# Expert-FFN slot pipeline: Vector-engine turn order, weight prefetch distance and release of the second-layer PSUM banks

A Trainium2 kernel in raw Bass, reviewed for correctness before it was run.

## The reference

~~~python
import numpy as np
import jax
import jax.numpy as jnp
def _softmax(x, axis=-1):
    return jax.nn.softmax(x, axis=axis)
def _gelu(x):
    return jax.nn.gelu(x, approximate=True)
def _silu(x):
    return jax.nn.silu(x)
def _sigmoid(x):
    return jax.nn.sigmoid(x)
def _layernorm(x, axis=-1, eps=1e-05):
    m = jnp.mean(x, axis=axis, keepdims=True)
    v = jnp.var(x, axis=axis, keepdims=True)
    return (x - m) / jnp.sqrt(v + eps)
def _scatter_add(tgt, idx, src, axis=0):
    return tgt.at[idx].add(src)
def _segment_sum(src, seg, n):
    return jax.ops.segment_sum(src, seg, n)
kernel_name = 'mk_audio_tower_d1_tok_audfeat512_r4_606d0a'
def setup_inputs(seed: int=0):
    np.random.seed(seed)
    _w = jnp.asarray
    def _rec_inputs():
        import jax
        import jax.numpy as jnp
        _rk = jax.random.key(seed)
        x = -3.53888e-05 + 1.00021 * jax.random.normal(jax.random.fold_in(_rk, 1), (16, 750, 23), jnp.float32)
        return x
    x = _rec_inputs()
    def _L0_tok_setup():
        import jax, jax.numpy as jnp
        import numpy as np
        CONTEXT = 5
        DILATION = 1
        BN_EPS = 1e-05
        def _tdnn_forward(x, W, b, gamma, beta):
            B, T, D = x.shape
            L = T - (CONTEXT - 1) * DILATION
            frames = jnp.stack([jax.lax.dynamic_slice_in_dim(x, k * DILATION, L, axis=1) for k in range(CONTEXT)], axis=2)
            patches = frames.reshape(B, L, CONTEXT * D)
            y = jnp.einsum('blf,of->blo', patches, W) + b
            y = jax.nn.relu(y)
            mean = jnp.mean(y, axis=(0, 1))
            var = jnp.var(y, axis=(0, 1))
            y = (y - mean) * jax.lax.rsqrt(var + BN_EPS) * gamma + beta
            return y
        key = jax.random.key(seed)
        k1, k2, k3 = jax.random.split(key, 3)
        B, T, D, O = (64, 1024, 23, 128)
        x = jax.random.normal(k1, (B, T, D), dtype=jnp.float32)
        fan_in = D * CONTEXT
        bound = 1.0 / np.sqrt(fan_in)
        W = jax.random.uniform(k2, (O, fan_in), dtype=jnp.float32, minval=-bound, maxval=bound)
        b = jax.random.uniform(k3, (O,), dtype=jnp.float32, minval=-bound, maxval=bound)
        gamma = jnp.ones((O,), dtype=jnp.float32)
        beta = jnp.zeros((O,), dtype=jnp.float32)
        return {'x': x, 'W': W, 'b': b, 'gamma': gamma, 'beta': beta}
    _L0_tok_all = _L0_tok_setup()
    _L0_tok_in = {k: v for k, v in _L0_tok_all.items() if k in ('W', 'b', 'gamma', 'beta')}
    del _L0_tok_all
    def _L0_attn_setup():
        import jax, jax.numpy as jnp
        import numpy as np
        N_HEAD = 8
        def _split_heads(x, n_head):
            b, s, c = x.shape
            return x.reshape(b, s, n_head, c // n_head).transpose(0, 2, 1, 3)
        key = jax.random.key(seed)
        ks = jax.random.split(key, 5)
        D = 128
        q = jax.random.normal(ks[0], (2, 1024, D), dtype=jnp.float32)
        s = 0.02
        Wq = jax.random.normal(ks[1], (D, D), dtype=jnp.float32) * s
        Wk = jax.random.normal(ks[2], (D, D), dtype=jnp.float32) * s
        Wv = jax.random.normal(ks[3], (D, D), dtype=jnp.float32) * s
        Wo = jax.random.normal(ks[4], (D, D), dtype=jnp.float32) * s
        z = jnp.zeros((D,), dtype=jnp.float32)
        return {'q': q, 'Wq': Wq, 'bq': z, 'Wk': Wk, 'bk': z, 'Wv': Wv, 'bv': z, 'Wo': Wo, 'bo': z}
    _L0_attn_all = _L0_attn_setup()
    _L0_attn_in = {k: v for k, v in _L0_attn_all.items() if k in ('Wq', 'bq', 'Wk', 'bk', 'Wv', 'bv', 'Wo', 'bo')}
    del _L0_attn_all
    def _L0_ffn_setup():
        import jax, jax.numpy as jnp
        import numpy as np
        B, S, D = (8, 1024, 128)
        H = 512
        O = 128
        E = 8
        TOP_K = 1
        key = jax.random.key(seed)
        ks = jax.random.split(key, 8)
        sc = 0.02
        return {'x': jax.random.normal(ks[0], (B, S, D), dtype=jnp.float32), 'Wr': jax.random.normal(ks[1], (D, E), dtype=jnp.float32) * sc, 'br': jnp.zeros((E,), dtype=jnp.float32), 'W1': jax.random.normal(ks[2], (E, D, H), dtype=jnp.float32) * sc, 'b1': jnp.zeros((E, H), dtype=jnp.float32), 'W2': jax.random.normal(ks[3], (E, H, O), dtype=jnp.float32) * sc, 'b2': jnp.zeros((E, O), dtype=jnp.float32)}
    _L0_ffn_all = _L0_ffn_setup()
    _L0_ffn_in = {k: v for k, v in _L0_ffn_all.items() if k in ('Wr', 'br', 'W1', 'b1', 'W2', 'b2')}
    del _L0_ffn_all
    return {'x': x, 'L0_tok_W': _L0_tok_in['W'], 'L0_tok_b': _L0_tok_in['b'], 'L0_tok_gamma': _L0_tok_in['gamma'], 'L0_tok_beta': _L0_tok_in['beta'], 'L0_attn_Wq': _L0_attn_in['Wq'], 'L0_attn_bq': _L0_attn_in['bq'], 'L0_attn_Wk': _L0_attn_in['Wk'], 'L0_attn_bk': _L0_attn_in['bk'], 'L0_attn_Wv': _L0_attn_in['Wv'], 'L0_attn_bv': _L0_attn_in['bv'], 'L0_attn_Wo': _L0_attn_in['Wo'], 'L0_attn_bo': _L0_attn_in['bo'], 'L0_ffn_Wr': _L0_ffn_in['Wr'], 'L0_ffn_br': _L0_ffn_in['br'], 'L0_ffn_W1': _L0_ffn_in['W1'], 'L0_ffn_b1': _L0_ffn_in['b1'], 'L0_ffn_W2': _L0_ffn_in['W2'], 'L0_ffn_b2': _L0_ffn_in['b2']}
def reference(x, L0_tok_W, L0_tok_b, L0_tok_gamma, L0_tok_beta, L0_attn_Wq, L0_attn_bq, L0_attn_Wk, L0_attn_bk, L0_attn_Wv, L0_attn_bv, L0_attn_Wo, L0_attn_bo, L0_ffn_Wr, L0_ffn_br, L0_ffn_W1, L0_ffn_b1, L0_ffn_W2, L0_ffn_b2):
    import jax
    import jax.numpy as jnp
    def _L0_tok_ref(x, W, b, gamma, beta):
        import jax, jax.numpy as jnp
        import numpy as np
        CONTEXT = 5
        DILATION = 1
        BN_EPS = 1e-05
        def _tdnn_forward(x, W, b, gamma, beta):
            B, T, D = x.shape
            L = T - (CONTEXT - 1) * DILATION
            frames = jnp.stack([jax.lax.dynamic_slice_in_dim(x, k * DILATION, L, axis=1) for k in range(CONTEXT)], axis=2)
            patches = frames.reshape(B, L, CONTEXT * D)
            y = jnp.einsum('blf,of->blo', patches, W) + b
            y = jax.nn.relu(y)
            mean = jnp.mean(y, axis=(0, 1))
            var = jnp.var(y, axis=(0, 1))
            y = (y - mean) * jax.lax.rsqrt(var + BN_EPS) * gamma + beta
            return y
        return _tdnn_forward(x, W, b, gamma, beta)
    def _L0_attn_ref(q, Wq, bq, Wk, bk, Wv, bv, Wo, bo):
        import jax, jax.numpy as jnp
        import numpy as np
        N_HEAD = 8
        def _split_heads(x, n_head):
            b, s, c = x.shape
            return x.reshape(b, s, n_head, c // n_head).transpose(0, 2, 1, 3)
        qp = _split_heads(q @ Wq.T + bq, N_HEAD)
        kp = _split_heads(q @ Wk.T + bk, N_HEAD)
        vp = _split_heads(q @ Wv.T + bv, N_HEAD)
        dh = qp.shape[-1]
        scale = 1.0 / jnp.sqrt(jnp.asarray(dh, dtype=qp.dtype))
        scores = jnp.einsum('bhqd,bhkd->bhqk', qp, kp) * scale
        probs = jax.nn.softmax(scores, axis=-1)
        attn = jnp.einsum('bhqk,bhkd->bhqd', probs, vp)
        b, h, s, _ = attn.shape
        merged = attn.transpose(0, 2, 1, 3).reshape(b, s, h * dh)
        return merged @ Wo.T + bo
    def _L0_ffn_ref(x, Wr, br, W1, b1, W2, b2):
        import jax, jax.numpy as jnp
        import numpy as np
        B, S, D = (8, 1024, 128)
        H = 512
        O = 128
        E = 8
        TOP_K = 1
        b, s, d = x.shape
        xf = x.reshape(-1, d)
        router_logits = xf @ Wr + br
        topk_logits, topk_idx = jax.lax.top_k(router_logits, TOP_K)
        topk_gates = jax.nn.softmax(topk_logits, axis=1)
        out = jnp.zeros((xf.shape[0], O), dtype=x.dtype)
        for k in range(TOP_K):
            idx_k = topk_idx[:, k]
            gate_k = topk_gates[:, k:k + 1]
            for e in range(E):
                h = jax.nn.relu(xf @ W1[e] + b1[e])
                oe = h @ W2[e] + b2[e]
                mask = (idx_k == e)[:, None]
                out = out + jnp.where(mask, gate_k * oe, 0.0)
        return out.reshape(b, s, O)
    h = _L0_tok_ref(x, L0_tok_W, L0_tok_b, L0_tok_gamma, L0_tok_beta)
    h = h + _L0_attn_ref(_layernorm(h, axis=-1), L0_attn_Wq, L0_attn_bq, L0_attn_Wk, L0_attn_bk, L0_attn_Wv, L0_attn_bv, L0_attn_Wo, L0_attn_bo)
    h = h + _L0_ffn_ref(_layernorm(h, axis=-1), L0_ffn_Wr, L0_ffn_br, L0_ffn_W1, L0_ffn_b1, L0_ffn_W2, L0_ffn_b2)
    return h
_drawn_inputs = setup_inputs
def setup_inputs(seed=0):
    import zlib
    import numpy as np
    out = dict(_drawn_inputs(seed))
    spreads = {'L0_tok_gamma': (1.0, 0.2),
     'L0_tok_beta': (0.0, 0.1),
     'L0_attn_bq': (0.0, 0.8),
     'L0_attn_bk': (0.0, 0.8),
     'L0_attn_bv': (0.0, 0.342),
     'L0_attn_bo': (0.0, 0.1),
     'L0_ffn_br': (0.0, 0.1),
     'L0_ffn_b1': (0.0, 0.285),
     'L0_ffn_b2': (0.0, 0.1)}
    factors = {'L0_attn_Wq': 8.0, 'L0_attn_Wk': 8.0, 'L0_attn_Wv': 6.776}
    for name, (base, spread) in spreads.items():
        noise = np.random.default_rng([zlib.crc32(name.encode()), seed]).standard_normal(out[name].shape)
        drawn = base * np.exp(spread * noise) if base else spread * noise
        out[name] = jnp.asarray(drawn.astype(out[name].dtype))
    for name, factor in factors.items():
        out[name] = (out[name] * factor).astype(out[name].dtype)
    return out
~~~

## The kernel before

This version passed the check below.

Parts that the change does not touch are left out, as marked.

~~~python
import concourse.bass as bass
from concourse import mybir
from contextlib import ExitStack
def audio_tower(
    nc: bass.Bass,
    x_t: bass.AP,
    tok_w: bass.AP,
    tok_b: bass.AP,
    gamma: bass.AP,
    beta: bass.AP,
    wq: bass.AP,
    bq: bass.AP,
    wk: bass.AP,
    bk: bass.AP,
    wv: bass.AP,
    bv: bass.AP,
    wo: bass.AP,
    bo: bass.AP,
    wr: bass.AP,
    br: bass.AP,
    w1: bass.AP,
    b1: bass.AP,
# ... lines 23 to 25 left out
):
# ... lines 27 to 29 left out
    ALU = mybir.AluOpType
    ACT = mybir.ActivationFunctionType
    AX = mybir.AxisListType
    FEAT, B, T = x_t.shape
    TAPS, D = tok_w.shape
    CONTEXT = TAPS // FEAT
    L = T - CONTEXT + 1
    HALF = L // 2
    H = 8
    DH = D // H
    NT = -(-L // D)
    LP = NT * D
    LAST = L - (NT - 1) * D
    GH = 4
    E, _, HID = w1.shape
    JH = HID // D
    EPS = 1e-5
    SCALE = DH ** -0.5
    NTOK = B * L
    CAP = (-(-NTOK // D) + 1) * D
    DEAD = E * CAP
    SLOTS = (NTOK + E * (D - 1)) // D + 1
    ROUND = 6
    FAR = 1 << 20
    ROW = 2 * D + 4
    ID, GATE = 2 * D, 2 * D + 1
    Q_PARTS = (0, 0, 1, 1, 0, 2)
    K_PARTS = (0, 1, 0, 1, 2, 0)
    KR = len(Q_PARTS) * DH
    KM = KR + 2
    STEPS = H * 2 * NT
    PASS = NT * GH
    GROUPS = STEPS // GH
    WEIGH_AT = (8, 10, 12, 14, 16, 18, 20, 22, 24, 26, 27, 28)
    N_ST, N_MX, N_P = 2, 3, 3
    CH = 2
    NCH = B // CH
    q_dram = nc.dram_tensor("q_parts_dram", (D, 3, L), bf16).ap()
    k_dram = nc.dram_tensor("k_parts_dram", (D, 3, L), bf16).ap()
    rows_dram = nc.dram_tensor("routed_rows_dram", (DEAD + D, ROW), fp32).ap()
    out_rows = out.rearrange("b t d -> (b t) d")
    ctx = ExitStack()
    with ctx:
        def sb(name, shape, dt=fp32):
            return ctx.enter_context(nc.sbuf_tensor(name, shape, dt))
        def sem(name):
            return ctx.enter_context(nc.semaphore(name))
# ... lines 77 to 142 left out
        W_ALL = B1 + JH
        w_sb = seq[:, 0:E * W_ALL].rearrange("p (e n) -> p e n", e=E)
        W_LAST = -(-E * W_ALL // LP)
# ... lines 146 to 150 left out
        tiles, cum, skip_e, zero_e = (sb(n, [1, E]) for n in ("tiles", "cum", "skip_e", "zero_e"))
        slot_f = k_part[0:1, :, :].rearrange("p a t -> p (a t)").bitcast(fp32)[:, 0:SLOTS * E]\
            .rearrange("p (s e) -> p s e", e=E)
        beyond = q_part[0:1, :, :].rearrange("p a t -> p (a t)").bitcast(fp32)[:, 0:SLOTS * E]\
            .rearrange("p (s e) -> p s e", e=E)
        beyond_w = o_un[0:1, :, :].rearrange("p a t -> p (a t)")[:, 0:SLOTS * E].rearrange("p (s e) -> p s e", e=E)
        slot_e, slot_r = sb("slot_e", [1, SLOTS]), sb("slot_r", [1, SLOTS])
        slot_e_i, slot_r_i = sb("slot_e_i", [1, SLOTS], i32), sb("slot_r_i", [1, SLOTS], i32)
        def of_ring(first, n):
            return p_ring[:, first:first + n]
        slot_rows = [of_ring(ROW * n, ROW) for n in range(ROUND)]
        slot_y = [of_ring(ROUND * ROW + D * n, D) for n in range(ROUND)]
# ... lines 163 to 165 left out
        N_W = len(slot_w)
        psum = ctx.enter_context(nc.psum_tensor("psum", [128, 8, 512], fp32))
# ... lines 168 to 206 left out
        s_pad = sem("s_pad")
        s_in = [sem(f"s_in{n}") for n in range(ROUND)]
        s_out = [sem(f"s_out{n}") for n in range(ROUND)]
        s_fx = sem("s_fx")
# ... lines 211 to 213 left out
        s_fw = sem("s_fw")
        s_f2 = sem("s_f2")
        s_fb = sem("s_fb")
        s_fy = sem("s_fy")
        s_apart_v = sem("s_apart_v")
        s_apart_p = sem("s_apart_p")
        FIRST_LOOP, LOOP_PAIRS = 1, (B - 3) // 2
        TASKS = (("MAX1", (1,), ()), ("OT0", (8,), (10,)), ("OT1", (12,), (14,)), ("HTOK", (16,), (18,)),
# ... lines 222 to 224 left out
        STAGE = {"V": 1, "MAX1": 0, "OT0": -1, "HTOK": 2, "OT1": -1, "MT": -1, "XNT": 2,
                 "PROJ": -1, "Q": 2, "MAX0": 1, "XN2T": -1, "K": 2, "LOGIT": -1, "RANK": -1}
        def live(i, ahead):
            return not isinstance(i, int) or 0 <= i + ahead < B
        def fills(name, bank):
            return sum(bool(at) for n, *banks in TASKS if n == name for at in
                       (banks if bank is None else banks[bank:bank + 1]))
        def fills_before(i, bank):
            def count(n):
                return sum(fills(name, bank) for name in STAGE if 0 <= n + STAGE[name] < B)
            if isinstance(i, int):
                return sum(count(n) for n in range(-2, i))
            return (i - FIRST_LOOP) * sum(fills(name, bank) for name in STAGE) \
                + sum(count(n) for n in range(-2, FIRST_LOOP))
        def fill(i, task, bank):
            k = 0
            for name, *_ in TASKS:
                if name == task:
                    return fills_before(i, None) + (k + 1 + bank)
                k += fills(name, None) if live(i, STAGE[name]) else 0
        def turn_of(i, task, bank):
            k = 0
            for name, *_ in TASKS:
                if name == task:
                    return fills_before(i, bank) + (k + 1)
                k += fills(name, bank) if live(i, STAGE[name]) else 0
        def run_bodies(engine, body):
            for i in range(-2, FIRST_LOOP):
# ... lines 253 to 256 left out
            for i in range(FIRST_LOOP + 2 * LOOP_PAIRS, B + 1):
                body(i, i % 2)
        def run_slots(engine, ahead, turn):
            for s in range(ROUND):
                turn(s, s, 0)
            rounds = (SLOTS - ahead) // ROUND
            with engine.Fori(1, rounds) as v:
                for u in range(ROUND):
                    turn(v * ROUND + u, u, v)
            for s in range(rounds * ROUND, SLOTS):
                turn(s, s % ROUND, s // ROUND)
        def later(s, n, r, k):
            return s + k, (n + k) % ROUND, r + (n + k) // ROUND
        def wait(engine, semaphore, value):
            if not isinstance(value, int) or value > 0:
                engine.wait_ge(semaphore, value)
        def wait_apart(engine, semaphore, value, counts):
            engine.wait_ge(semaphore, value)
            engine.sem_inc(counts, 1)
        def kn(kt):
            return LAST if kt == NT - 1 else D
        def step_of(s):
            p, kt, j = s // PASS, s % PASS // GH, s % GH
            return p // 2, p % 2, kt, GH * (p // 2) + j, j
        nc.disable_value_cache = True
        block = ctx.enter_context(nc.Block())
        @block.sync
        def _(sp):
# ... lines 285 to 306 left out
            def body(i, par):
                if live(i, 1):
                    wait(sp, s_st, STEPS * i if live(i, -1) else 0)
                    load_group(1 - par, 1)
                if live(i, 0):
                    sp.wait_ge(s_free[0], turn_of(i, "MAX1", 0))
                    for n in range(2):
                        sp.dma_start(q_rows[par][KR + n:KR + n + 1, GH:H, 0:L],
                                     max_rows[1][GH * n:GH * (n + 1), :]).then_inc(s_mrow, 16)
                if isinstance(i, int) and i == W_LAST + 2:
                    sp.wait_ge(s_ln2, W_LAST * 3 + 1)
                    sp.dma_start(w_sb[:, :, W1:W1 + HID], w1.rearrange("e p n -> p e n")).then_inc(s_w, 16)
# ... lines 319 to 343 left out
            def load_slot(s, n, r):
                if not isinstance(r, int) or r > 0:
                    sp.wait_ge(s_out[n], r * 16)
                first = sp.value_load(slot_r_i[0:1, bass.ds(s, 1)], min_val=0, max_val=DEAD)
                sp.dma_start(slot_rows[n][:, :], rows_dram[bass.ds(first, D), :]).then_inc(s_in[n], 16)
            run_slots(sp, 0, load_slot)
            for n in range(ROUND):
                sp.wait_ge(s_out[n], 16 * len(range(n, SLOTS, ROUND)))
        @block.gpsimd
        def _(pool):
# ... lines 354 to 384 left out
            def split(b, full, rest, part, k):
                nc.gpsimd.tensor_tensor(rest[:, :], full[:, :], part[:, 0, :], ALU.subtract).then_inc(s_split, 1)
                wait_apart(pool, s_split, b * 6 + (k + 1), s_apart_p)
                nc.gpsimd.tensor_scalar(part[:, 1, :], rest[:, :], 1.0, None, ALU.mult).then_inc(s_split, 1)
                pool.wait_ge(s_split, b * 6 + (k + 2))
                nc.gpsimd.tensor_tensor(part[:, 2, :], rest[:, :], part[:, 1, :], ALU.subtract).then_inc(s_split, 1)
            def body(i, par):
                if live(i, 2):
# ... lines 393 to 399 left out
                    last.then_inc(s_ln_p, 1)
                    nc.gpsimd.tensor_tensor(seq[:, bass.ds(b * LP, LP)].rearrange("p (t d) -> p t d", t=NT),
                                            h_cur[:, :, :], bo_bc[:, :].unsqueeze(1).to_broadcast([128, NT, D]),
                                            ALU.add).then_inc(s_ln_p, 1)
# ... lines 404 to 420 left out
                if live(i, -1):
                    pool.wait_ge(s_rk, r * 4 + 4)
                    wait_apart(pool, s_rt, r * 10 + 10, s_apart_p)
                    for t in range(NT):
                        pool.indirect_dma_start(
                            out=rows_dram, out_offset=bass.IndirectOffsetOnAxis(ap=pos_i[:, t:t + 1], axis=0),
                            in_=rows[:, t, :], in_offset=None, bounds_check=DEAD - 1, oob_is_err=False)\
                            .then_inc(s_scat, 16)
            run_bodies(pool, body)
            nc.gpsimd.iota(slot_f[:, :, :], [[1, SLOTS], [0, E]], base=0, channel_multiplier=0,
                           allow_small_or_imprecise_dtypes=True).then_inc(s_pool_c, 1)
            pool.wait_ge(s_tab, 2)
            for e in range(E + 1):
                pool.indirect_dma_start(
                    out=rows_dram, out_offset=bass.IndirectOffsetOnAxis(ap=pad_pos_i[:, e:e + 1], axis=0),
                    in_=pad_row[:, :], in_offset=None, bounds_check=DEAD + D - 1, oob_is_err=False)\
                    .then_inc(s_pad, 16)
            def store_slot(s, n, r):
                pool.wait_ge(s_fy, s + 1)
                wait_apart(pool, s_in[n], r * 16 + 16, s_apart_p)
                pool.indirect_dma_start(
                    out=out_rows,
                    out_offset=bass.IndirectOffsetOnAxis(ap=slot_rows[n][:, ID:ID + 1].bitcast(i32), axis=0),
                    in_=slot_y[n][:, :], in_offset=None, bounds_check=NTOK - 1, oob_is_err=False)\
                    .then_inc(s_out[n], 16)
            run_slots(pool, 0, store_slot)
        @block.scalar
        def _(act):
# ... lines 449 to 456 left out
            def normed(b, k):
                last = nc.scalar.activation(h_t[:, HALF * k:HALF * (k + 1)], seq[:, bass.ds(b * LP + HALF * k, HALF)],
                                            ACT.Identity, bias=bn_shift[:, 0:1], scale=bn_scale[:, 0:1])
                if k == 1:
# ... lines 461 to 466 left out
            def max_out(i, b, g, name):
                act.wait_ge(s_misc, fill(i, name, 0))
                wait(act, s_mrow, (b - 1) * 64 + 32 * (g + 1) if not isinstance(b, int) or b > 0 else 0)
                nc.scalar.copy(max_rows[g][:, :], misc_b[0:2 * GH, 0:L]).then_inc(s_free[0], 1)
            def q_or_k(i, name, bank, k):
                full, part, bias, scale = {"Q": (q_full, q_part, bq4, SCALE), "K": (k_full, k_part, bk_sb, 1.0)}[name]
                dst = (full[:, :] if k == 0 else part[:, 0, :])[:, HALF * bank:HALF * (bank + 1)]
                if k == 0:
                    act.wait_ge(s_misc, fill(i, name, bank))
# ... lines 476 to 479 left out
            def body(i, par):
                for s in range(STEPS):
                    if live(i, 0):
                        g, qh, kt, h, j = step_of(s)
                        G = s // GH
# ... lines 485 to 489 left out
                    if s % PASS == 5:
                        b, p = (i, s // PASS - 1) if s >= PASS else (i - 1, 3)
                        if live(i, 0 if s >= PASS else -1):
                            act.wait_ge(s_pv, b * GROUPS + NT * (p + 1))
                            if p < 2 and live(i, -1):
# ... lines 495 to 526 left out
            def relu(s, n):
                act.wait_ge(s_f1, s + 1)
                act.wait_ge(s_fw, s + 1)
                if not isinstance(s, int) or s >= 2:
                    act.wait_ge(s_f2, s - 1)
                for k in range(JH):
                    last = nc.scalar.activation(slot_ht[n % 2][:, D * k:D * (k + 1)],
                                                psum[:, 2 + n % 2, D * k:D * (k + 1)], ACT.Relu,
                                                bias=slot_w[n % N_W][:, B1 + k:B1 + k + 1])
                last.then_inc(s_fr, 1)
            def xt_evac(s, n):
                act.wait_ge(s_fx, s + 1)
                if not isinstance(s, int) or s >= 2:
                    act.wait_ge(s_f1, s - 1)
                nc.scalar.copy(slot_xt[n % 2][:, :], psum[:, n % 2, 0:D]).then_inc(s_fxt, 1)
            def act_turn(s, n, r):
                if not isinstance(s, int) or s + 1 < SLOTS:
                    xt_evac(s + 1, n + 1)
                relu(s, n)
            xt_evac(0, 0)
            run_slots(act, 1, act_turn)
        @block.vector
        def _(dve):
# ... lines 550 to 560 left out
            dve.wait_ge(s_const, 16 * 12)
            nc.vector.tensor_scalar(bq4[:, :], bq_sb[:, :], SCALE, None, ALU.mult).then_inc(s_vec_c, 1)
            for n in range(2 * B):
                dve.wait_ge(s_tok_y, n + 1)
# ... lines 565 to 569 left out
            dve.wait_ge(s_tok_st, 2 * B + 1)
            nc.vector.tensor_scalar(bn_var[:, :], bn_mv[:, 1:2], EPS, None, ALU.add).then_inc(s_tok_st, 1)
            dve.wait_ge(s_bn_pow, 1)
            nc.vector.tensor_tensor(bn_scale[:, :], bn_rstd[:, :], gamma_sb[:, :], ALU.mult).then_inc(s_tok_st, 1)
# ... lines 574 to 578 left out
            def layer_stats(b, k, tiles_of, st, mean_var, out_var, counter):
# ... lines 580 to 584 left out
                elif k < 5:
# ... lines 586 to 589 left out
                    if k == 4:
                        last.then_inc(counter, 1)
                else:
                    dve.wait_ge(counter, b * 3 + 2)
                    nc.vector.tensor_scalar(out_var[:, :], mean_var[:, :, 1], EPS, None, ALU.add)\
                      .then_inc(counter, 1)
            def maxima(b, g):
# ... lines 597 to 607 left out
            def normalise(i, r, c, bank, k):
                o = misc[bank][:, 0:3 * D].rearrange("p (n c) -> p n c", c=32)
                n = 2 * c + bank
                if k == 0:
                    dve.wait_ge(s_misc, fill(i, f"OT{c}", bank))
                    nc.vector.reciprocal(r_den[:, n, :], o[:, :, DH]).then_inc(s_den, 1)
                else:
                    dve.wait_ge(s_den, r * 4 + (n + 1))
                    nc.vector.tensor_tensor(
# ... lines 617 to 626 left out
            def residual(i, r, k):
# ... lines 628 to 631 left out
                nc.vector.tensor_tensor(
                    rows[:, 3 * k:3 * (k + 1), 0:D], misc[k][:, 0:3 * D].rearrange("p (t d) -> p t d", t=3),
                    seq[:, bass.ds(r * LP + 3 * D * k, 3 * D)].rearrange("p (t d) -> p t d", t=3), ALU.add)\
                    .then_inc(s_free[k], 1)
            def per(a):
                return a[:, :].unsqueeze(2).to_broadcast([128, NT, E])
            def router(i, r, k):
                if k == 0:
# ... lines 640 to 667 left out
                elif k == 8:
                    dve.wait_ge(s_gate, r + 1)
                    nc.vector.reciprocal(g_inv[:, :], g_exp[:, :]).then_inc(s_rt, 1)
                else:
                    dve.wait_ge(s_rt, r * 10 + 8)
                    nc.vector.tensor_tensor(rows[:, :, GATE], g_exp[:, :], g_inv[:, :], ALU.mult).then_inc(s_rt, 1)
            def ranks(i, r, k):
# ... lines 675 to 691 left out
                elif k == 4:
                    dve.wait_ge(s_rk, r * 4 + 3)
                    nc.vector.tensor_tensor(pos_i[:, :], pos[:, :], far[:, :], ALU.add).then_inc(s_rk, 1)
                else:
                    dve.wait_ge(s_rk, r * 4 + 1)
                    nc.vector.tensor_scalar(tok_id[:, :], tok_id[:, :], float(L), None, ALU.add).then_inc(s_rt, 1)
            def body(i, par):
                for s in range(STEPS):
                    if live(i, 1):
                        dve.wait_ge(s_mx, (i + 1) * STEPS + (s + 1))
                        nc.vector.tensor_reduce(half_max[:, s:s + 1], mx_bank[s % N_MX][:, 0:HALF], AX.X, ALU.max)\
                          .then_inc(s_red, 1)
                        if s % 48 == 47:
                            maxima(i + 1, s // 48)
                    if 9 <= s < 17 and live(i, -1):
                        normalise(i, i - 1, (s - 9) // 4, (s - 9) % 4 // 2, (s - 9) % 2)
                    if 20 <= s < 26 and live(i, 2):
                        if s == 20:
                            for bank in range(2):
                                dve.wait_ge(s_free[bank], turn_of(i, "HTOK", bank))
                        layer_stats(i + 2, s - 20, h_cur, stats, mv, var_eps, s_ln)
                    if s in (26, 27) and live(i, 1):
                        bias_values(i, par, s - 26)
                    if s in (36, 39) and live(i, -1):
                        residual(i, i - 1, s // 39)
                    if 40 <= s < 46 and live(i, -1):
                        if s == 40:
                            for bank in range(2):
                                dve.wait_ge(s_free[bank], turn_of(i, "PROJ", bank))
                        layer_stats(i - 1, s - 40, rows, stats2, mv2, var_eps2, s_ln2)
                    if 68 <= s < 76 and live(i, -1):
                        router(i, i - 1, s - 68)
                    if 80 <= s < 82 and live(i, -1):
                        router(i, i - 1, s - 72)
                    if 82 <= s < 88 and live(i, -1):
                        ranks(i, i - 1, s - 82)
            run_bodies(dve, body)
            dve.wait_ge(s_pool_c, 3)
            nc.vector.tensor_scalar(pad_pos[:, 0:E], next_row[:, :], lane[:, 0:1], None, ALU.add)
            nc.vector.tensor_scalar(pad_pos[:, E:E + 1], lane[:, :], float(DEAD), None, ALU.add).then_inc(s_tab, 1)
            dve.wait_ge(s_tab, 1)
            nc.vector.tensor_copy(pad_pos_i[:, :], pad_pos[:, :]).then_inc(s_tab, 1)
            nc.vector.tensor_tensor(count1[:, :], next_row[0:1, :], region[0:1, :], ALU.subtract).then_inc(s_tab, 1)
            dve.wait_ge(s_tab, 3)
            nc.vector.tensor_scalar(tiles_f[:, :], count1[:, :], 1.0 / D, (D - 1) / D - (D - 1) / (2 * D),
                                    ALU.mult, ALU.add).then_inc(s_tab, 1)
            dve.wait_ge(s_tab, 4)
            nc.vector.tensor_copy(tiles_i[:, :], tiles_f[:, :]).then_inc(s_tab, 1)
            dve.wait_ge(s_tab, 5)
            nc.vector.tensor_copy(tiles[:, :], tiles_i[:, :]).then_inc(s_tab, 1)
            dve.wait_ge(s_tab, 6)
            nc.vector.tensor_tensor_scan(cum[:, :], tiles[:, :], zero_e[:, :], 0.0, ALU.add, ALU.add)
            nc.vector.tensor_scalar(skip_e[:, :], tiles[:, :], -float(D), float(CAP), ALU.mult, ALU.add)\
              .then_inc(s_tab, 1)
            dve.wait_ge(s_tab, 7)
            bc = lambda a: a[:, :].unsqueeze(1).to_broadcast([1, SLOTS, E])
            nc.vector.tensor_tensor(beyond[:, :, :], slot_f[:, :, :], bc(cum), ALU.is_ge).then_inc(s_tab, 1)
            dve.wait_ge(s_tab, 8)
            nc.vector.tensor_tensor(beyond_w[:, :, :], beyond[:, :, :], bc(skip_e), ALU.mult)
            nc.vector.reduce_sum(slot_e[:, :], beyond[:, :, :], AX.X).then_inc(s_tab, 1)
            dve.wait_ge(s_tab, 9)
            nc.vector.reduce_sum(slot_r[:, :], beyond_w[:, :, :], AX.X)
            nc.vector.tensor_scalar(slot_e_i[:, :], slot_e[:, :], float(E - 1), None, ALU.min).then_inc(s_tab, 1)
            dve.wait_ge(s_tab, 10)
            nc.vector.scalar_tensor_tensor(slot_r[:, :], slot_f[:, :, 0], float(D), slot_r[:, :], ALU.mult, ALU.add)\
              .then_inc(s_tab, 1)
            dve.wait_ge(s_tab, 11)
            nc.vector.tensor_scalar(slot_r_i[:, :], slot_r[:, :], float(DEAD), None, ALU.min).then_inc(s_tab, 1)
            dve.wait_ge(s_tab, 12)
            dve.wait_ge(s_w, 16 * (E + 3))
            def weights(s, n):
                e = dve.value_load(slot_e_i[0:1, bass.ds(s, 1)], min_val=0, max_val=E - 1)
                if not isinstance(s, int) or s >= N_W:
                    dve.wait_ge(s_f2, s - (N_W - 1))
                nc.vector.tensor_copy(slot_w[n % N_W].unsqueeze(1), w_sb[:, bass.ds(e, 1), :]).then_inc(s_fw, 1)
            def result(s, n, r):
                dve.wait_ge(s_f2, s + 1)
                dve.wait_ge(s_in[n], r * 16 + 16)
                if not isinstance(r, int) or r > 0:
                    dve.wait_ge(s_out[n], r * 16)
                nc.vector.tensor_tensor(slot_y[n][:, :], psum[:, 6 + n % 2, 0:D], slot_w[n % N_W][:, B2:B2 + D],
                                        ALU.add).then_inc(s_fb, 1)
                dve.wait_ge(s_fb, s + 1)
                nc.vector.scalar_tensor_tensor(slot_y[n][:, :], slot_y[n][:, :], slot_rows[n][:, GATE:GATE + 1],
                                               slot_rows[n][:, 0:D], ALU.mult, ALU.add).then_inc(s_fy, 1)
            def dve_turn(s, n, r):
                if not isinstance(s, int) or s + 2 < SLOTS:
                    weights(s + 2, n + 2)
                result(s, n, r)
            weights(0, 0)
            weights(1, 1)
            run_slots(dve, 2, dve_turn)
        @block.tensor
        def _(pe):
            pe.wait_ge(s_tokw, 16 * 2)
            for n in range(2 * B):
                c, b, half = n // (2 * CH), n // 2, n % 2
                if n % (2 * CH) == 0:
                    pe.wait_ge(s_patch[c % N_P], 16 * CONTEXT * (c // N_P + 1))
                if n >= 8:
                    pe.wait_ge(s_tok_y, n - 7)
                nc.tensor.matmul(psum[:, n % 8, 0:HALF], tok_w_sb[:, :],
                                 patches[:, c % N_P, b % CH, half * HALF:(half + 1) * HALF],
                                 start=True, stop=True).then_inc(s_tok, 1)
            pe.wait_ge(s_tok_y, 2 * B)
            pe.wait_ge(s_pool_c, 2)
            pe.wait_ge(s_vec_c, 1)
            pe.wait_ge(s_const, 16 * 12)
            def transposes(bank, src):
                for n in range(3):
                    last = nc.tensor.transpose(misc[bank][:, D * n:D * (n + 1)], src(3 * bank + n), ident[:, :])
                return last
            def task(i, par, name, bank, k, pieces):
                if k == 0:
                    wait(pe, s_free[bank], turn_of(i, name, bank) - 1)
                if name == "V":
                    t = 3 * bank + k
                    last = nc.tensor.matmul(misc[bank][:, D * k:D * (k + 1)], xn_t[:, D * t:D * (t + 1)], wv_sb[:, :],
                                            start=True, stop=True)
                elif name in ("MAX0", "MAX1"):
                    g = int(name[3])
                    pe.wait_ge(s_max, (i + (1 - g)) * 6 + 3 * (g + 1))
                    for t in range(NT):
                        last = nc.tensor.transpose(misc_b[0:2 * GH, D * t:D * (t + 1)],
                                                   max_parts[:, g, t, :, :].rearrange("p a h -> p (a h)"), identb[:, :])
                elif name in ("OT0", "OT1"):
                    pe.wait_ge(s_o, (i - 1) * 4 + 4)
                    t0 = 3 * int(name[2])
                    last = transposes(bank, lambda n: o_un[:, n % 2, D * (t0 + n // 2):D * (t0 + n // 2 + 1)])
                elif name == "HTOK":
                    pe.wait_ge(s_ht, (i + 2) + 1)
                    last = transposes(bank, lambda t: h_t[:, D * t:D * (t + 1)])
                elif name == "MT":
                    pe.wait_ge(s_free[1], turn_of(i, f"OT{bank}", 1))
                    last = transposes(bank, lambda t: merged[:, t, :])
                elif name == "XNT":
                    pe.wait_ge(s_ln_p, (i + 2) * 3 + 2)
                    last = transposes(bank, lambda t: xn[:, t, :])
                elif name == "PROJ":
                    t = 3 * bank + k
                    last = nc.tensor.matmul(misc[bank][:, D * k:D * (k + 1)], merged_t[:, D * t:D * (t + 1)],
                                            wo_sb[:, :], start=True, stop=True)
                elif name in ("Q", "K"):
                    first, n = (0, HALF // 2) if k == 0 else (HALF // 2, HALF - HALF // 2)
                    last = nc.tensor.matmul(misc[bank][:, first:first + n], (wq_sb if name == "Q" else wk_sb)[:, :],
                                            xn_t[:, bank * HALF + first:bank * HALF + first + n],
                                            start=True, stop=True)
                elif name == "XN2T":
                    pe.wait_ge(s_ln2_p, (i - 1) * 2 + 2)
                    last = transposes(bank, lambda t: rows[:, t, D:2 * D])
                elif name == "LOGIT":
                    if k == 0:
                        pe.wait_ge(s_free[1], turn_of(i, "XN2T", 1))
                    for t in range(3 * k, 3 * (k + 1)):
                        last = nc.tensor.matmul(misc[0][:, E * t:E * (t + 1)], xn2_t[:, D * t:D * (t + 1)],
                                                wr_sb[:, :], start=True, stop=True)
                elif bank == 0:
# ... lines 849 to 855 left out
                    last = nc.tensor.matmul(misc[0][:, 0:NT * E], ones_b[:, :], zero_b[:, :], start=False, stop=True)
                else:
                    for t in range(NT):
                        last = nc.tensor.matmul(misc[1][:, 0:E], ones_b[:, :], onehot[:, t, :],
                                                start=t == 0, stop=t == NT - 1)
                if k == pieces - 1:
                    last.then_inc(s_misc, 1)
            def weigh(b, par, G, k):
                p, kt = G // NT, G % NT
                first, n = (0, HALF // 2) if k == 0 else (HALF // 2, HALF - HALF // 2)
                if k == 0:
                    pe.wait_ge(s_exp, b * STEPS + GH * (G + 1))
                    if kt == 0:
                        wait(pe, s_o, b * 4 + p)
                for j in range(GH):
                    last = nc.tensor.matmul(o_bank[32 * j:32 * (j + 1), first:first + n],
                                            values[par][0:kn(kt), kt, GH * (p // 2) + j, :],
                                            probs[0:kn(kt), G % N_P, j, first:first + n],
                                            start=kt == 0 and k == 0, stop=kt == NT - 1, skip_group_check=True)
                if k == 1:
                    last.then_inc(s_pv, 1)
            def body(i, par):
                for s in range(STEPS):
                    if live(i, 0):
                        g, qh, kt, h, j = step_of(s)
                        if s % 48 == 0:
                            pe.wait_ge(s_mrow, i * 64 + 32 * (g + 1))
                        wait(pe, s_exp, i * STEPS + (s + 1 - N_ST))
                        nc.tensor.matmul(st_bank[s % N_ST][0:kn(kt), 0:HALF],
                                         k_rows[par][0:KM, h, D * kt:D * kt + kn(kt)],
                                         q_rows[par][0:KM, h, qh * HALF:(qh + 1) * HALF],
                                         start=True, stop=True).then_inc(s_st, 1)
                    if live(i, 1):
                        b, h, t, half = i + 1, s // 12, s % 12 // 2, s % 2
                        if s % 48 == 0:
                            pe.wait_ge(s_ld[s // 48], b * 192 + 192)
                        wait(pe, s_red, b * STEPS + (s + 1 - N_MX))
                        nc.tensor.matmul(mx_bank[s % N_MX][:, 0:HALF], q_rows[1 - par][0:KR, h, D * t:D * (t + 1)],
                                         k_rows[1 - par][0:KR, h, half * HALF:(half + 1) * HALF],
                                         start=True, stop=True).then_inc(s_mx, 1)
                    for n, after in enumerate(WEIGH_AT):
                        p = (s - after) // PASS
                        if (s - after) % PASS == 0 and live(i, 0 if p >= 0 else -1):
                            weigh(i if p >= 0 else i - 1, par if p >= 0 else 1 - par, p % 4 * NT + n // 2, n % 2)
                    for name, *banks in TASKS:
                        for bank, at in enumerate(banks):
                            if s in at and live(i, STAGE[name]):
                                task(i, par, name, bank, at.index(s), len(at))
            run_bodies(pe, body)
            pe.wait_ge(s_tab, 12)
            def x_t_slot(s, n, r):
                pe.wait_ge(s_in[n], r * 16 + 16)
                if not isinstance(s, int) or s >= 2:
                    pe.wait_ge(s_fxt, s - 1)
                nc.tensor.transpose(psum[:, n % 2, 0:D], slot_rows[n][:, D:2 * D], ident[:, :]).then_inc(s_fx, 1)
            def layer1(s, n):
                pe.wait_ge(s_fw, s + 1)
                pe.wait_ge(s_fxt, s + 1)
                if not isinstance(s, int) or s >= 2:
                    pe.wait_ge(s_fr, s - 1)
                for k in range(JH):
                    last = nc.tensor.matmul(psum[:, 2 + n % 2, D * k:D * (k + 1)],
                                            slot_w[n % N_W][:, W1 + D * k:W1 + D * (k + 1)], slot_xt[n % 2][:, :],
                                            start=True, stop=True)
                last.then_inc(s_f1, 1)
            def layer2(s, n):
                pe.wait_ge(s_fr, s + 1)
                if not isinstance(s, int) or s >= 2:
                    pe.wait_ge(s_fy, s - 1)
                for k in range(JH):
                    last = nc.tensor.matmul(psum[:, 6 + n % 2, 0:D], slot_ht[n % 2][:, D * k:D * (k + 1)],
                                            slot_w[n % N_W][:, W2 + D * k:W2 + D * (k + 1)],
                                            start=k == 0, stop=k == JH - 1)
                last.then_inc(s_f2, 1)
            def pe_turn(s, n, r):
                if not isinstance(s, int) or s + 1 < SLOTS:
                    layer1(s + 1, n + 1)
                if not isinstance(s, int) or s + 2 < SLOTS:
                    x_t_slot(*later(s, n, r, 2))
                layer2(s, n)
            x_t_slot(0, 0, 0)
            layer1(0, 0)
            x_t_slot(1, 1, 0)
            run_slots(pe, 2, pe_turn)
def kernel(**inputs):
    import numpy as np
    import concourse.bacc as bacc
    from concourse.bass_utils import run_bass_kernel_spmd
    def a(name):
        return np.asarray(inputs[name])
    b1 = a("L0_ffn_b1")
    channels, taps = inputs["L0_tok_W"].shape
    arrays = {
        "x_t": a("x").transpose(2, 0, 1),
        "tok_w": a("L0_tok_W").T, "tok_b": a("L0_tok_b"), "gamma": a("L0_tok_gamma"), "beta": a("L0_tok_beta"),
        "wq": a("L0_attn_Wq").T, "bq": a("L0_attn_bq"), "wk": a("L0_attn_Wk").T, "bk": a("L0_attn_bk"),
        "wv": a("L0_attn_Wv").T, "bv": a("L0_attn_bv"), "wo": a("L0_attn_Wo").T, "bo": a("L0_attn_bo"),
        "wr": a("L0_ffn_Wr"), "br": a("L0_ffn_br"), "w1": a("L0_ffn_W1"), "b1": b1.reshape(b1.shape[0], -1, channels).transpose(2, 0, 1),
        "w2": a("L0_ffn_W2"), "b2": a("L0_ffn_b2"),
    }
    arrays = {f"in_{n}_dram": np.ascontiguousarray(v) for n, v in arrays.items()}
    nc = bacc.Bacc("TRN2", target_bir_lowering=False, num_devices=1)
    args = [nc.dram_tensor(n, v.shape, mybir.dt.from_np(v.dtype), kind="ExternalInput").ap()
            for n, v in arrays.items()]
    b, frames, feat = inputs["x"].shape
    shape = (b, frames - taps // feat + 1, channels)
    args.append(nc.dram_tensor("out_dram", shape, mybir.dt.float32, kind="ExternalOutput").ap())
    audio_tower(nc, *args)
    return run_bass_kernel_spmd(nc, [arrays], core_ids=[0]).results[0]["out_dram"]
~~~

## The change

The change reorders the Vector engine's work per expert slot. Each turn evacuates the second-layer result first and then refills the freed weight buffer for slot `s + N_W`, so weights are fetched as far ahead as the ring allows. The refill sits between the bias add and the gated residual, which hides the wait on `s_fb`. The Tensor engine may reuse a second-layer PSUM bank as soon as the bias add has read it (`s_fb`), without waiting for the final slot result (`s_fy`).

~~~diff
--- before.py
+++ after.py
@@ -758,30 +758,29 @@
             dve.wait_ge(s_tab, 11)
             nc.vector.tensor_scalar(slot_r_i[:, :], slot_r[:, :], float(DEAD), None, ALU.min).then_inc(s_tab, 1)
             dve.wait_ge(s_tab, 12)
             dve.wait_ge(s_w, 16 * (E + 3))
-            def weights(s, n):
-                e = dve.value_load(slot_e_i[0:1, bass.ds(s, 1)], min_val=0, max_val=E - 1)
-                if not isinstance(s, int) or s >= N_W:
-                    dve.wait_ge(s_f2, s - (N_W - 1))
+            def expert_of(s):
+                return dve.value_load(slot_e_i[0:1, bass.ds(s, 1)], min_val=0, max_val=E - 1)
+            def weights(e, n):
                 nc.vector.tensor_copy(slot_w[n % N_W].unsqueeze(1), w_sb[:, bass.ds(e, 1), :]).then_inc(s_fw, 1)
-            def result(s, n, r):
-                dve.wait_ge(s_f2, s + 1)
-                dve.wait_ge(s_in[n], r * 16 + 16)
+            def dve_turn(s, n, r):
+                more = not isinstance(s, int) or s + N_W < SLOTS
+                e = expert_of(s + N_W) if more else None
                 if not isinstance(r, int) or r > 0:
                     dve.wait_ge(s_out[n], r * 16)
+                dve.wait_ge(s_f2, s + 1)
                 nc.vector.tensor_tensor(slot_y[n][:, :], psum[:, 6 + n % 2, 0:D], slot_w[n % N_W][:, B2:B2 + D],
                                         ALU.add).then_inc(s_fb, 1)
+                if more:
+                    weights(e, n)
+                dve.wait_ge(s_in[n], r * 16 + 16)
                 dve.wait_ge(s_fb, s + 1)
                 nc.vector.scalar_tensor_tensor(slot_y[n][:, :], slot_y[n][:, :], slot_rows[n][:, GATE:GATE + 1],
                                                slot_rows[n][:, 0:D], ALU.mult, ALU.add).then_inc(s_fy, 1)
-            def dve_turn(s, n, r):
-                if not isinstance(s, int) or s + 2 < SLOTS:
-                    weights(s + 2, n + 2)
-                result(s, n, r)
-            weights(0, 0)
-            weights(1, 1)
-            run_slots(dve, 2, dve_turn)
+            for s in range(N_W):
+                weights(expert_of(s), s)
+            run_slots(dve, N_W, dve_turn)
         @block.tensor
         def _(pe):
             pe.wait_ge(s_tokw, 16 * 2)
             for n in range(2 * B):
@@ -920,9 +919,9 @@
                 last.then_inc(s_f1, 1)
             def layer2(s, n):
                 pe.wait_ge(s_fr, s + 1)
                 if not isinstance(s, int) or s >= 2:
-                    pe.wait_ge(s_fy, s - 1)
+                    pe.wait_ge(s_fb, s - 1)
                 for k in range(JH):
                     last = nc.tensor.matmul(psum[:, 6 + n % 2, 0:D], slot_ht[n % 2][:, D * k:D * (k + 1)],
                                             slot_w[n % N_W][:, W2 + D * k:W2 + D * (k + 1)],
                                             start=k == 0, stop=k == JH - 1)
~~~

## The check

The check is the build for the chip, then a run in the instruction-level simulator with its race detector on. The run must end, and the outputs must be finite and agree with the reference within bounds. The ways it can end:

A. it passes
B. a data race: two accesses to the same memory (SBUF, PSUM or DRAM) that nothing orders, a PSUM bank conflict among them
C. a semaphore race: a wait that different increments can meet, or an increment or clear that is not ordered with a wait and can change what the wait sees
D. deadlock or hang: instructions wait on each other for ever, whether the build finds the cycle, the simulator stops, or the run times out
E. NaN or inf turns up in an output or on the way
F. wrong values: finite, but they differ from the reference by more than the check allows
G. a read of memory that was never written or still holds another tile's data, or an access out of bounds
H. the build refuses the kernel: no space, an operand or instruction that the hardware rules do not allow, or a check of the builder such as low-precision accumulation
I. the chip stops the program with an error

## The review, before the run

**Sizes.** L = 746, NTOK = 11936, and SLOTS = (11936 + 8·127)//128 + 1 = 102. The value of `N_W`, `len(slot_w)`, is not shown. It must divide ROUND = 6, because buffers are picked by `n % N_W` with `n` restarting every six slots. It cannot be 2, since the old `weights(s + 2)` would then have overwritten the B2 columns before `result(s)` read them. Three is the natural value.

**Weight ring `slot_w`.**
- The refill in turn `s` overwrites the buffer of slot `s`. Its readers are `layer1` (W1), `relu` (B1), `layer2` (W2) and the Vector bias add (B2).
- `dve.wait_ge(s_f2, s + 1)` comes first. `layer2(s)` waits `s_fr >= s + 1`, and `relu(s)` waits `s_f1 >= s + 1`, so all PE and ACT reads are finished. The dropped `s_f2, s - (N_W - 1)` wait is subsumed.
- The index is right: (s + N_W) mod N_W equals n mod N_W.
- The preamble fills the first `N_W` buffers. With `N_W` = 3, `weights(2)` previously ran before `result(0)` with no extra wait, so nothing is exposed earlier.

**Least trusted place.** The bias add reads `slot_w[n % N_W][:, B2:B2 + D]`, and the very next Vector instruction, `nc.vector.tensor_copy(slot_w[n % N_W]...)`, writes the same columns. The wait on `s_fb` now comes only after it. Before, that wait separated the two. This is a write after read on one in-order engine. The later instruction's stream follows the earlier one's, so the old bytes have been read. The Trainium skill's page "VectorE: DVE Perf Modes" warns about the opposite case, a read after an unwaited write. The true read-after-write, `slot_y` into `scalar_tensor_tensor`, keeps `dve.wait_ge(s_fb, s + 1)`. A detector that demands a completion wait for every same-engine overlap would report a race here. The wait before the in-place `tok_id` update shows that the author sometimes waits in similar places.

**`s_fw` counts.** The preamble gives `N_W` increments, and each turn with `s + N_W < SLOTS` gives one, for 102 in total. The (s+1)th increment belongs to slot `s`, which matches `wait_ge(s_fw, s + 1)` in `layer1` and `relu`.

**PSUM banks 6 and 7.** `layer2(s)` reuses the bank of slot s − 2, whose only reader is the bias add. That instruction raises `s_fb` to s − 1, which is the new wait value. The final multiply-add touches SBUF only, so `s_fy` was not needed. All `s_fb` increments come from one instruction stream in order.

**`slot_y` and `slot_rows`.**
- The bias add still waits `s_out[n] >= r * 16`, so the earlier store from that buffer has finished.
- `s_in[n]` is now awaited just before the only Vector instruction that reads `slot_rows`.
- Reloading `slot_rows[n]` needs the store, which needs `s_fy`, which follows `s_f2`. That chain also covers the PE transpose of the old rows.

**Loop bounds.** `run_slots(dve, N_W, ...)` gives (102 − 3)//6 = 16 rounds. The dynamic loop covers slots 6 to 95, and the tail covers 96 to 101. The largest looped expert index is 95 + 3 = 98. The tail loads 99, 100 and 101, then sets `more` false.

**Register `e`.** It lives across two waits and one instruction with static operands. The old code also computed a dynamic wait between load and use. `slot_e_i` is final after `s_tab` 12.

**Deadlock.** The bias add of slot `s` needs the store of s − 6 and `layer2(s)`. `layer2(s)` needs the bias add of s − 2 and weights already issued. `layer1(s + 1)` needs weights from turn s − 2 or from the preamble. Every edge points to earlier work.

**Numerics.** The arithmetic, operands and per-slot result are unchanged.

Chances: A 66%, B 22%, C 2%, D 3%, E 1%, F 2%, G 2%, H 1%, I 1%.

Forecast: A

## The result

The version failed with a data race.

~~~text
RaceCondition: Single-core race (core 0)
WRITE(seq) without proper synchronization with prior op READ(seq) which is DVE instruction #2583, but this WRITE is only synchronized with DVE instructions through #2581.
Prior Instruction I-10006 : DVE TensorTensor wait:S[s_f2]>=1 out=[dt.float32@p_ring_set+1560:[[4476, 128], [1, 128]]] in=[dt.float32@psum_set+3072:[[4096, 128], [1, 128]], dt.float32@seq_set+10272:[[12288, 128], [1, 128]]] op=AluOpType.add  update:S[s_fb]++1
Current Instruction I-10007 : DVE TensorCopy out=[dt.float32@seq_set+9248:[[12288, 128], [1, 1156]]] in=[dt.float32@seq_set:R[DVE_tmp_10012][[12288, 128], [1, 1156]]]  update:S[s_fw]++1
~~~

## The repair

A later version passed the same check. Against the failing version:

~~~diff
--- before.py
+++ after.py
@@ -765,22 +765,22 @@
                 nc.vector.tensor_copy(slot_w[n % N_W].unsqueeze(1), w_sb[:, bass.ds(e, 1), :]).then_inc(s_fw, 1)
             def dve_turn(s, n, r):
                 more = not isinstance(s, int) or s + N_W < SLOTS
                 e = expert_of(s + N_W) if more else None
                 if not isinstance(r, int) or r > 0:
                     dve.wait_ge(s_out[n], r * 16)
                 dve.wait_ge(s_f2, s + 1)
                 nc.vector.tensor_tensor(slot_y[n][:, :], psum[:, 6 + n % 2, 0:D], slot_w[n % N_W][:, B2:B2 + D],
                                         ALU.add).then_inc(s_fb, 1)
+                dve.wait_ge(s_fb, s + 1)
                 if more:
                     weights(e, n)
                 dve.wait_ge(s_in[n], r * 16 + 16)
-                dve.wait_ge(s_fb, s + 1)
                 nc.vector.scalar_tensor_tensor(slot_y[n][:, :], slot_y[n][:, :], slot_rows[n][:, GATE:GATE + 1],
                                                slot_rows[n][:, 0:D], ALU.mult, ALU.add).then_inc(s_fy, 1)
             for s in range(N_W):
                 weights(expert_of(s), s)
             run_slots(dve, N_W, dve_turn)
         @block.tensor
         def _(pe):
             pe.wait_ge(s_tokw, 16 * 2)
             for n in range(2 * B):
~~~

## Which parts matter

Each of these was run through the same check:

- only the part of the repair at lines 774 to 774 (from `if more:`) of the failing version: passed the check
- only the part of the repair at lines 777 to 777 (from `dve.wait_ge(s_fb, s + 1)`) of the failing version: failed with a data race, as before

## Why

The fault is in `dve_turn`. The bias add `nc.vector.tensor_tensor(slot_y[n][:, :], psum[:, 6 + n % 2, 0:D], slot_w[n % N_W][:, B2:B2 + D], ALU.add)` is followed directly by `weights(e, n)`. That call runs `nc.vector.tensor_copy(slot_w[n % N_W].unsqueeze(1), ...)` into the same buffer. No wait stands between the read and the write.

The message can be placed exactly:

- The prior instruction waits `S[s_f2]>=1`. The code waits `s_f2` at `s + 1`, so this is slot 0.
- Its output is `p_ring_set+1560`, which is ROUND·ROW = 6·260, the start of `slot_y[0]`.
- Its PSUM input is at 3072 = 6·512, which is bank 6.
- Its second input is `seq` columns 10272 to 10399.
- The current instruction writes `seq` columns 9248 to 10403, which is 1156 columns. Since 8·1156 = 9248, this is the buffer just after `w_sb`.
- The read starts 1024 columns into that buffer and lies wholly inside the write.

The tool prints no wait on the TensorCopy. The wait nearest before it, `dve.wait_ge(s_f2, s + 1)`, stands ahead of the bias add. It orders the refill after the PE and ACT readers of the buffer, and says nothing about the bias add itself. The message says this: the write is synchronized only through DVE instruction #2581, and the read is #2583. The semaphore that marks the end of that read, `s_fb`, is awaited on the Vector engine only later, after the refill.

The old order did not have this gap. There, `result` ended with `dve.wait_ge(s_fb, s + 1)` and the final multiply-add. The next refill came only in the following turn, into a buffer whose last bias add was already covered by that wait.

The repair has two parts. Inserting `dve.wait_ge(s_fb, s + 1)` before `if more:` is the cure, and run alone it passed. It makes the copy wait for the completion of the instruction that reads B2, so the order is real and not just hidden from the detector. Deleting the later `dve.wait_ge(s_fb, s + 1)` does nothing for the race. Run alone, it failed as before. With the earlier wait in place the later one repeats it, because the earlier wait is unconditional and still protects the read of `slot_y[n]` by `scalar_tensor_tensor`, including in the last turns where `more` is false.

The rest of the change needed no repair, though the prefetch distance `N_W` is what sends the refill into the buffer just read. The `s_fb` wait in `layer2`, the dropped `s_f2, s - (N_W - 1)` wait, the prefetch distance `N_W` and the later `s_in` wait all stand in the repaired version, which passed.

The tool reported slot 0. By the code, every turn with `more` true has the same pair, but no later trip is shown. Which instruction is #2581 is not settled either.

## On a chip

Nothing shown measures this on a chip. The Trainium skill's "VectorE: DVE Perf Modes" reports stale reads for a same-engine read after an unwaited write, and says that a next op that is not held starts earlier, but gives no case of a later op writing bytes that an earlier op reads. By the code, the copy reaches the B2 columns only after hundreds of elements while the add reads just 128, so damage looks unlikely, which is an inference and not run.

## The review in hindsight

The review found the exact pair, named it the least trusted place, and said that a detector demanding a completion wait would report a race. It then gave B 22% and chose A.

The step that went wrong is: "This is a write after read on one in-order engine. The later instruction's stream follows the earlier one's, so the old bytes have been read." That argues about what the hardware probably does. The check, however, includes a race detector, and the review assumed without support that issue order on one engine would count as order for it. The page it cited covers reads after writes and gives no licence for the reverse.

The code offered a firmer test. Before the change, a completion wait on `s_fb` lay between each bias add and the next refill of its buffer. The review noted this ("Before, that wait separated the two") and also noted the wait before the in-place `tok_id` update. Removing the only completion wait between an access and an overlapping write, in hand-synchronized code that had passed, called for a line that replaces it. There was none.

The remaining checks, on `s_fw` counts, the PSUM banks and loop bounds, agree with the repaired version passing.

## What to carry to other kernels

When a change moves a buffer refill next to the last reader of that buffer, look for a wait on that reader's own completion semaphore before the refill, even when both run on one engine. A wait placed ahead of the reader can cover other engines' readers but not this one. Here the race detector counted an overlapping write after a read on the Vector engine as unordered without such a wait, so program order alone should not close the suspicion.
